# Pacing of the per-feature row gathers on the GpSimd queue with waits on the gathers' own completion semaphores

A Trainium2 kernel in raw Bass, reviewed for correctness before it was run.

## The reference

~~~python
import numpy as np
import jax
import jax.numpy as jnp
def _softmax(x, axis=-1):
    return jax.nn.softmax(x, axis=axis)
def _gelu(x):
    return jax.nn.gelu(x, approximate=True)
def _silu(x):
    return jax.nn.silu(x)
def _sigmoid(x):
    return jax.nn.sigmoid(x)
def _layernorm(x, axis=-1, eps=1e-05):
    m = jnp.mean(x, axis=axis, keepdims=True)
    v = jnp.var(x, axis=axis, keepdims=True)
    return (x - m) / jnp.sqrt(v + eps)
def _scatter_add(tgt, idx, src, axis=0):
    return tgt.at[idx].add(src)
def _segment_sum(src, seg, n):
    return jax.ops.segment_sum(src, seg, n)
kernel_name = 'mk_dlrm_tower_d1_rec_r8_f5af3c'
def setup_inputs(seed: int=0):
    np.random.seed(seed)
    _w = jnp.asarray
    def _rec_inputs():
        import jax
        import jax.numpy as jnp
        _tk = jax.random.key(seed)
        dense_ctx = jax.random.normal(jax.random.fold_in(_tk, 190), (2048, 16), jnp.float32)
        ids = jnp.stack([jax.random.randint(jax.random.fold_in(_tk, 200 + f), (2048,), 0, v, jnp.int32) for f, v in enumerate([1000, 1250, 1000, 1000, 1250, 1250, 125000, 12500, 1250, 12500, 1250, 1250, 1250, 1250, 1250, 12500, 1000, 12500, 1000, 12500, 1000, 1250, 12500, 1000, 1000, 1000, 1000])], axis=1)
        tbl_0 = 0.05 * jax.random.normal(jax.random.fold_in(_tk, 500 + 0), (1000, 128), jnp.float32)
        tbl_1 = 0.05 * jax.random.normal(jax.random.fold_in(_tk, 500 + 1), (1250, 128), jnp.float32)
        tbl_2 = 0.05 * jax.random.normal(jax.random.fold_in(_tk, 500 + 2), (1000, 128), jnp.float32)
        tbl_3 = 0.05 * jax.random.normal(jax.random.fold_in(_tk, 500 + 3), (1000, 128), jnp.float32)
        tbl_4 = 0.05 * jax.random.normal(jax.random.fold_in(_tk, 500 + 4), (1250, 128), jnp.float32)
        tbl_5 = 0.05 * jax.random.normal(jax.random.fold_in(_tk, 500 + 5), (1250, 128), jnp.float32)
        tbl_6 = 0.05 * jax.random.normal(jax.random.fold_in(_tk, 500 + 6), (125000, 128), jnp.float32)
        tbl_7 = 0.05 * jax.random.normal(jax.random.fold_in(_tk, 500 + 7), (12500, 128), jnp.float32)
        tbl_8 = 0.05 * jax.random.normal(jax.random.fold_in(_tk, 500 + 8), (1250, 128), jnp.float32)
        tbl_9 = 0.05 * jax.random.normal(jax.random.fold_in(_tk, 500 + 9), (12500, 128), jnp.float32)
        tbl_10 = 0.05 * jax.random.normal(jax.random.fold_in(_tk, 500 + 10), (1250, 128), jnp.float32)
        tbl_11 = 0.05 * jax.random.normal(jax.random.fold_in(_tk, 500 + 11), (1250, 128), jnp.float32)
        tbl_12 = 0.05 * jax.random.normal(jax.random.fold_in(_tk, 500 + 12), (1250, 128), jnp.float32)
        tbl_13 = 0.05 * jax.random.normal(jax.random.fold_in(_tk, 500 + 13), (1250, 128), jnp.float32)
        tbl_14 = 0.05 * jax.random.normal(jax.random.fold_in(_tk, 500 + 14), (1250, 128), jnp.float32)
        tbl_15 = 0.05 * jax.random.normal(jax.random.fold_in(_tk, 500 + 15), (12500, 128), jnp.float32)
        tbl_16 = 0.05 * jax.random.normal(jax.random.fold_in(_tk, 500 + 16), (1000, 128), jnp.float32)
        tbl_17 = 0.05 * jax.random.normal(jax.random.fold_in(_tk, 500 + 17), (12500, 128), jnp.float32)
        tbl_18 = 0.05 * jax.random.normal(jax.random.fold_in(_tk, 500 + 18), (1000, 128), jnp.float32)
        tbl_19 = 0.05 * jax.random.normal(jax.random.fold_in(_tk, 500 + 19), (12500, 128), jnp.float32)
        tbl_20 = 0.05 * jax.random.normal(jax.random.fold_in(_tk, 500 + 20), (1000, 128), jnp.float32)
        tbl_21 = 0.05 * jax.random.normal(jax.random.fold_in(_tk, 500 + 21), (1250, 128), jnp.float32)
        tbl_22 = 0.05 * jax.random.normal(jax.random.fold_in(_tk, 500 + 22), (12500, 128), jnp.float32)
        tbl_23 = 0.05 * jax.random.normal(jax.random.fold_in(_tk, 500 + 23), (1000, 128), jnp.float32)
        tbl_24 = 0.05 * jax.random.normal(jax.random.fold_in(_tk, 500 + 24), (1000, 128), jnp.float32)
        tbl_25 = 0.05 * jax.random.normal(jax.random.fold_in(_tk, 500 + 25), (1000, 128), jnp.float32)
        tbl_26 = 0.05 * jax.random.normal(jax.random.fold_in(_tk, 500 + 26), (1000, 128), jnp.float32)
        _rk = jax.random.fold_in(_tk, 7)
        W_top1 = 0.0521996 * jax.random.normal(jax.random.fold_in(_tk, 801), (367, 512), jnp.float32)
        W_top2 = 0.0441942 * jax.random.normal(jax.random.fold_in(_tk, 802), (512, 256), jnp.float32)
        W_top3 = 0.0625 * jax.random.normal(jax.random.fold_in(_tk, 803), (256, 1), jnp.float32)
        b_top1 = jnp.zeros((512,), jnp.float32)
        b_top2 = jnp.zeros((256,), jnp.float32)
        return (dense_ctx, ids, tbl_0, tbl_1, tbl_2, tbl_3, tbl_4, tbl_5, tbl_6, tbl_7, tbl_8, tbl_9, tbl_10, tbl_11, tbl_12, tbl_13, tbl_14, tbl_15, tbl_16, tbl_17, tbl_18, tbl_19, tbl_20, tbl_21, tbl_22, tbl_23, tbl_24, tbl_25, tbl_26, W_top1, b_top1, W_top2, b_top2, W_top3)
    dense_ctx, ids, tbl_0, tbl_1, tbl_2, tbl_3, tbl_4, tbl_5, tbl_6, tbl_7, tbl_8, tbl_9, tbl_10, tbl_11, tbl_12, tbl_13, tbl_14, tbl_15, tbl_16, tbl_17, tbl_18, tbl_19, tbl_20, tbl_21, tbl_22, tbl_23, tbl_24, tbl_25, tbl_26, W_top1, b_top1, W_top2, b_top2, W_top3 = _rec_inputs()
    def _L0_rec_setup():
        import jax, jax.numpy as jnp
        import numpy as np
        def _tri_indices(num_feas):
            return np.array([i * num_feas + j for j in range(1, num_feas) for i in range(j)], dtype=np.int32)
        key = jax.random.key(seed)
        batch, num_feas, embed_dim = (2048, 27, 128)
        inputs = jax.random.normal(key, (batch, num_feas, embed_dim), dtype=jnp.float32)
        return {'inputs': inputs, 'num_feas': num_feas}
    _L0_rec_all = _L0_rec_setup()
    _L0_rec_in = {k: v for k, v in _L0_rec_all.items() if k in ()}
    del _L0_rec_all
    return {'dense_ctx': dense_ctx, 'ids': ids, 'tbl_0': tbl_0, 'tbl_1': tbl_1, 'tbl_2': tbl_2, 'tbl_3': tbl_3, 'tbl_4': tbl_4, 'tbl_5': tbl_5, 'tbl_6': tbl_6, 'tbl_7': tbl_7, 'tbl_8': tbl_8, 'tbl_9': tbl_9, 'tbl_10': tbl_10, 'tbl_11': tbl_11, 'tbl_12': tbl_12, 'tbl_13': tbl_13, 'tbl_14': tbl_14, 'tbl_15': tbl_15, 'tbl_16': tbl_16, 'tbl_17': tbl_17, 'tbl_18': tbl_18, 'tbl_19': tbl_19, 'tbl_20': tbl_20, 'tbl_21': tbl_21, 'tbl_22': tbl_22, 'tbl_23': tbl_23, 'tbl_24': tbl_24, 'tbl_25': tbl_25, 'tbl_26': tbl_26, 'W_top1': W_top1, 'b_top1': b_top1, 'W_top2': W_top2, 'b_top2': b_top2, 'W_top3': W_top3}
def reference(dense_ctx, ids, tbl_0, tbl_1, tbl_2, tbl_3, tbl_4, tbl_5, tbl_6, tbl_7, tbl_8, tbl_9, tbl_10, tbl_11, tbl_12, tbl_13, tbl_14, tbl_15, tbl_16, tbl_17, tbl_18, tbl_19, tbl_20, tbl_21, tbl_22, tbl_23, tbl_24, tbl_25, tbl_26, W_top1, b_top1, W_top2, b_top2, W_top3):
    import jax
    import jax.numpy as jnp
    def _L0_rec_ref(inputs, num_feas):
        import jax, jax.numpy as jnp
        import numpy as np
        def _tri_indices(num_feas):
            return np.array([i * num_feas + j for j in range(1, num_feas) for i in range(j)], dtype=np.int32)
        dot = jnp.einsum('bnd,bmd->bnm', inputs, inputs)
        idx = jnp.asarray(_tri_indices(num_feas))
        flat = dot.reshape(inputs.shape[0], num_feas * num_feas)
        return flat[:, idx]
    e = jnp.stack([tbl_0[ids[:, 0]], tbl_1[ids[:, 1]], tbl_2[ids[:, 2]], tbl_3[ids[:, 3]], tbl_4[ids[:, 4]], tbl_5[ids[:, 5]], tbl_6[ids[:, 6]], tbl_7[ids[:, 7]], tbl_8[ids[:, 8]], tbl_9[ids[:, 9]], tbl_10[ids[:, 10]], tbl_11[ids[:, 11]], tbl_12[ids[:, 12]], tbl_13[ids[:, 13]], tbl_14[ids[:, 14]], tbl_15[ids[:, 15]], tbl_16[ids[:, 16]], tbl_17[ids[:, 17]], tbl_18[ids[:, 18]], tbl_19[ids[:, 19]], tbl_20[ids[:, 20]], tbl_21[ids[:, 21]], tbl_22[ids[:, 22]], tbl_23[ids[:, 23]], tbl_24[ids[:, 24]], tbl_25[ids[:, 25]], tbl_26[ids[:, 26]]], axis=1)
    z = _L0_rec_ref(e, 27)
    z = z.reshape(z.shape[0], -1)
    h = jnp.concatenate([z, dense_ctx], axis=1)
    h = jnp.maximum(h @ W_top1 + b_top1, 0.0)
    h = jnp.maximum(h @ W_top2 + b_top2, 0.0)
    y = h @ W_top3
    return y
_drawn_inputs = setup_inputs
def setup_inputs(seed=0):
    import zlib
    import numpy as np
    out = dict(_drawn_inputs(seed))
    spreads = {'b_top1': (0.0, 0.1), 'b_top2': (0.0, 0.1)}
    factors = {}
    for name, (base, spread) in spreads.items():
        noise = np.random.default_rng([zlib.crc32(name.encode()), seed]).standard_normal(out[name].shape)
        drawn = base * np.exp(spread * noise) if base else spread * noise
        out[name] = jnp.asarray(drawn.astype(out[name].dtype))
    for name, factor in factors.items():
        out[name] = (out[name] * factor).astype(out[name].dtype)
    return out
~~~

## The kernel before

This version passed the check below.

~~~python
from contextlib import ExitStack
import numpy as np
import concourse.bass as bass
from concourse import mybir
F32 = mybir.dt.float32
F32R = mybir.dt.float32r
I32 = mybir.dt.int32
ALU = mybir.AluOpType
ACT = mybir.ActivationFunctionType
P = 128
B, NF, D, CTX = 2048, 27, 128, 16
H1, H2 = 512, 256
TILES = 2
PAIRS = B // (TILES * P)
W = TILES * P
SIZES = [1000, 1250, 1000, 1000, 1250, 1250, 125000, 12500, 1250, 12500, 1250, 1250, 1250, 1250,
         1250, 12500, 1000, 12500, 1000, 12500, 1000, 1250, 12500, 1000, 1000, 1000, 1000]
MM_ROWS, CH = 1000, 8
MP = MM_ROWS // CH
NM = 8
MM_TABLES = [f for f in range(NF) if SIZES[f] == MM_ROWS][:NM]
GATHERED = [f for f in range(NF) if f not in MM_TABLES]
NG = len(GATHERED)
SLOTS = GATHERED + MM_TABLES
PARTS = 2
STAGES = 4
OH = 4
ACT_ONEHOTS = (5, 7)
LOOK_TABLES, TR_TABLES = 2, 4
TR = [range(a, min(a + TR_TABLES, NG)) for a in range(0, NG, TR_TABLES)]
NT = len(TR)
LATE = range(NM - TR_TABLES, NM)
class Jobs:
    def __init__(self, look, look_by_dve, tr):
        self.look, self.tr, self.all = look, tr, look + TILES * tr
        self.bank = [k % 2 for k in range(look)] + TILES * [0, 2, 3, 4, 5, 1][:tr]
        self.by_dve = look_by_dve + TILES * [k % 2 for k in range(tr)]
    def after_tile(self, t):
        return range(self.look + (t + 1) * self.tr)
EVERY = Jobs(NM // LOOK_TABLES, [0, 1, 0, 0], NT)
FINAL = Jobs((NM - len(LATE)) // LOOK_TABLES, [0, 1], NT + 1)
DVE_JOBS = sum(EVERY.by_dve)
ACT_JOBS = EVERY.all - DVE_JOBS
NJ = NF - 1
Q, G = 4, 32
GS = 8
STEPS = G // GS
SHIFTS, RUN = NF // 2, 9
PAIRS_CH = SHIFTS * RUN
KCH = NF // RUN
CTX_CH = [P - PAIRS_CH, CTX - (P - PAIRS_CH), 0]
K1 = [PAIRS_CH + n for n in CTX_CH]
JEXT = NF + SHIFTS
SLOT = 32
GM = (Q - 1) * SLOT + NF
MLP_JOBS = 6
BANKS = 2
N1, N2 = H1 // P, H2 // P
LAST_LAYERS = [("z", 0), ("h1", 0), ("z", 1), ("h2", 0), ("h1", 1), ("y", 0), ("h2", 1), ("y", 1)]
def first_layer_rows():
    rows = []
    for c in range(KCH):
        for s in range(1, SHIFTS + 1):
            for r in range(RUN):
                i = c * RUN + r
                a, b = sorted((SLOTS[i], SLOTS[(i + s) % NF]))
                rows.append(b * (b - 1) // 2 + a)
        rows += [NF * (NF - 1) // 2 + sum(CTX_CH[:c]) + k for k in range(CTX_CH[c])]
    return rows
def dlrm_tower(nc, ids, ids_mm, ident_in, dense_ctx, tables, W1, b1, W2, b2, W3, out):
    with ExitStack() as ctx:
        def sb(name, shape, dt):
            return ctx.enter_context(nc.sbuf_tensor(name, shape, dt))
        def ps(name, shape):
            return ctx.enter_context(nc.psum_tensor(name, shape, F32))
        def sem(name):
            return ctx.enter_context(nc.semaphore(name))
        def sb_view(tile, first, dims, start=0, count=P):
            full = tile[:]
            pitch = full.ap[0][0]
            return bass.AP(full.tensor, start * pitch + first, [[pitch, count], *dims])
        ident = sb("ident", [P, P], F32)
        row_of = sb("row_of", [P, CH], F32)
        row_of_i = sb("row_of_i", [P, CH], I32)
        w1_sb = sb("w1_sb", [P, KCH, H1], F32)
        w2_sb = sb("w2_sb", [P, N1, H2], F32)
        w3_sb = sb("w3_sb", [P, N2], F32)
        b1_sb = sb("b1_sb", [P, N1], F32)
        b2_sb = sb("b2_sb", [P, N2], F32)
        parts = sb("parts", [P, NM, PARTS, CH * D], F32R)
        idx = sb("idx", [P, TILES, NF], I32)
        rows = sb("rows", [P, TILES, NG, D], F32)
        late_rows = sb("late_rows", [P, TILES, len(LATE), D], F32)
        ids_b = sb("ids_b", [P, NM, W], I32)
        ids_f = sb("ids_f", [P, NM, W], F32)
        onehot = sb("onehot", [P, OH, CH, W], F32R)
        embT = sb("embT", [P, TILES, P, SLOT], F32)
        blocks = sb("blocks", [P, TILES, NJ, G], F32)
        turned = sb("turned", [P, TILES, JEXT * 32], F32)
        z = sb("z", [P, TILES, KCH, P], F32)
        zT = sb("zT", [P, KCH, W], F32)
        h1 = sb("h1", [P, N1, W], F32)
        h2 = sb("h2", [P, N2, W], F32)
        y = sb("y", [1, W], F32)
        stage = [turned[:, t, 0:CH * D] for t in range(TILES)] + [
            sb_view(h1, 0, [[1, CH * D]]), sb_view(blocks, 0, [[1, CH * D]])]
        emb_ps = [ps(f"emb_ps{k}", [P, 512]) for k in range(2)]
        gram_ps = [ps(f"gram_ps{k}", [P, 2, 512]) for k in range(2)]
        mlp_ps = [ps(f"mlp_ps{k}", [P, 512]) for k in range(2)]
        s_const = sem("s_const")
        s_w1 = sem("s_w1")
        s_stage = [sem(f"s_stage{k}") for k in range(STAGES)]
        s_high = sem("s_high")
        s_low = sem("s_low")
        s_rowi = sem("s_rowi")
        s_row = sem("s_row")
        s_pad = sem("s_pad")
        s_idx = [sem(f"s_idx{t}") for t in range(TILES)]
        s_idsb = sem("s_idsb")
        s_ids_a = sem("s_ids_a")
        s_conv_a = sem("s_conv_a")
        s_ctx = sem("s_ctx")
        s_rows = [[sem(f"s_rows{t}_{k}") for k in range(NT)] for t in range(TILES)]
        s_late = [sem(f"s_late{t}") for t in range(TILES)]
        pool_waited = sem("pool_waited")
        sp_waited = sem("sp_waited")
        s_ids = sem("s_ids")
        s_onehot = sem("s_onehot")
        s_away = sem("s_away")
        onehot_act = sem("onehot_act")
        emb_filled = sem("emb_filled")
        emb_act = sem("emb_act")
        emb_dve = sem("emb_dve")
        gram_filled = sem("gram_filled")
        gram_dve = sem("gram_dve")
        gram_act = sem("gram_act")
        s_turned = sem("s_turned")
        s_ext = sem("s_ext")
        s_z = sem("s_z")
        mlp_filled = sem("mlp_filled")
        mlp_moved = sem("mlp_moved")
        s_out = sem("s_out")
        def past(eng, s, value):
            if not (isinstance(value, int) and value <= 0):
                eng.wait_ge(s, value)
        def sweep(eng, body):
            body(0, True, False)
            with eng.Fori(1, PAIRS - 1) as p:
                body(p, False, False)
            body(PAIRS - 1, False, True)
        def emb_bank(jobs, job):
            bank = jobs.bank[job]
            return emb_ps[bank][:] if bank < 2 else gram_ps[bank // 2 - 1][:, bank % 2, :]
        def wait_moved(eng, p, jobs, job):
            by_dve = sum(jobs.by_dve[:job + 1])
            if jobs.by_dve[job]:
                eng.wait_ge(emb_dve, p * DVE_JOBS + by_dve)
            else:
                eng.wait_ge(emb_act, p * ACT_JOBS + job + 1 - by_dve)
        def lookup_views(k):
            return (sb_view(embT, NG + LOOK_TABLES * k, [[1, LOOK_TABLES], [SLOT, W]]),
                    emb_ps[k % 2][:].rearrange("d (f b) -> d f b", f=LOOK_TABLES))
        def row_views(jobs, t, k):
            n, slot = (len(TR[k]), TR[k][0]) if k < NT else (len(LATE), NG + LATE[0])
            return (sb_view(embT, t * P * SLOT + slot, [[1, n], [SLOT, P]]),
                    emb_bank(jobs, jobs.look + t * jobs.tr + k)[:, 0:n * P].rearrange("d (f b) -> d f b", f=n))
        def block_views(t, s, q):
            src = gram_ps[s % 2][q * 32:q * 32 + NF, :, 0:4 * Q * NJ].rearrange("i h (g c) -> i h g c", g=4)
            return (sb_view(blocks, t * NJ * G + GS * s, [[4, 2], [1, 4], [G, NJ]], q * 32, NF),
                    src[:, :, :, q * NJ:(q + 1) * NJ])
        block = ctx.enter_context(nc.Block())
        @block.sync
        def _(sp):
            def load_ids(p):
                src = ids_mm[:, bass.ts(p, W)]
                sp.dma_start(ids_b[:], src.partition_broadcast(P)).then_inc(s_idsb, 16)
            def load_first_ids(a, b, landed):
                sp.dma_start(ids_b[:, a:b, :], ids_mm[a:b, 0:W].partition_broadcast(P)).then_inc(landed, 16)
            def load_idx(p, t):
                sp.dma_start(idx[:, t, :], ids[bass.ts(p * TILES + t, P), :]).then_inc(s_idx[t], 16)
            def load_table(k):
                src = tables[MM_TABLES[k]].rearrange("(p c) d -> p (c d)", c=CH)
                sp.dma_start(stage[k % STAGES][0:MP, :], src).then_inc(s_stage[k % STAGES], 16)
            def store_y(p):
                sp.dma_start(out[bass.ts(p, W), :].rearrange("n o -> o n"), y[:]).then_inc(s_out, 16)
            sp.sem_inc(s_out, 16)
            load_idx(0, 0)
            load_idx(0, 1)
            load_first_ids(0, 2, s_ids_a)
            load_table(0)
            load_table(1)
            load_first_ids(2, NM, s_idsb)
            load_table(2)
            load_table(3)
            for k in range(STAGES, NM):
                sp.wait_ge(s_high, k - STAGES + 1)
                sp.wait_ge(s_low, k - STAGES + 1)
                load_table(k)
            sp.dma_start(ident[:], ident_in).then_inc(s_const, 16)
            for c in range(KCH):
                at = sum(K1[:c])
                sp.dma_start(w1_sb[0:K1[c], c, :], W1[at:at + K1[c], :]).then_inc(s_w1, 16)
            sp.dma_start(w2_sb[:], W2.rearrange("(k p) n -> p k n", p=P)).then_inc(s_const, 16)
            with nc.allow_non_contiguous_dma(reason="short vectors, once"):
                sp.dma_start(w3_sb[:], W3.rearrange("(k p) n -> p (k n)", p=P)).then_inc(s_const, 16)
                sp.dma_start(b1_sb[:], b1.rearrange("(k p) -> p k", p=P)).then_inc(s_const, 16)
                sp.dma_start(b2_sb[:], b2.rearrange("(k p) -> p k", p=P)).then_inc(s_const, 16)
            def body(p, first, last):
                if not last:
                    sp.wait_ge(s_ids, p + 1)
                    load_ids(p + 1)
                if first:
                    sp.wait_ge(s_pad, 1)
                past(sp, mlp_filled, (p - 1) * MLP_JOBS + TILES)
                src = dense_ctx[bass.ts(p, W), :].rearrange("(t p) c -> p t c", p=P)
                for c in range(KCH):
                    if CTX_CH[c]:
                        at = sum(CTX_CH[:c])
                        sp.dma_start(z[:, :, c, PAIRS_CH:PAIRS_CH + CTX_CH[c]], src[:, :, at:at + CTX_CH[c]]
                                     ).then_inc(s_ctx, 16)
                if not last:
                    for t in range(TILES):
                        for k in range(NT):
                            sp.wait_ge(s_rows[t][k], (p + 1) * 16 * len(TR[k]))
                            sp.sem_inc(sp_waited, 1)
                        load_idx(p + 1, t)
                if not first:
                    sp.wait_ge(mlp_moved, BANKS + p * MLP_JOBS)
                    store_y(p - 1)
            sweep(sp, body)
            sp.wait_ge(mlp_moved, BANKS + (PAIRS - 1) * MLP_JOBS + len(LAST_LAYERS))
            store_y(PAIRS - 1)
            sp.wait_ge(s_out, (PAIRS + 1) * 16)
        @block.gpsimd
        def _(pool):
            pool.iota(row_of_i[:], [[1, CH]], base=0, channel_multiplier=CH).then_inc(s_rowi, 1)
            def body(p, first, last):
                for t in range(TILES):
                    pool.wait_ge(s_idx[t], (p + 1) * 16)
                    for k in range(NT):
                        past(pool, emb_filled, (p - 1) * EVERY.all + EVERY.look + t * NT + k + 1)
                        pool.sem_inc(pool_waited, 1)
                        for n in TR[k]:
                            f = GATHERED[n]
                            pool.indirect_dma_start(rows[:, t, n, :], None, tables[f],
                                                    bass.IndirectOffsetOnAxis(idx[:, t, f:f + 1], 0)
                                                    ).then_inc(s_rows[t][k], 16)
                    if last:
                        for n, f in enumerate(LATE):
                            g = MM_TABLES[f]
                            pool.indirect_dma_start(late_rows[:, t, n, :], None, tables[g],
                                                    bass.IndirectOffsetOnAxis(idx[:, t, g:g + 1], 0)
                                                    ).then_inc(s_late[t], 16)
            sweep(pool, body)
        @block.scalar
        def _(act):
            def split_high(k):
                act.wait_ge(s_stage[k % STAGES], 16 * (k // STAGES + 1))
                nc.scalar.activation(parts[0:MP, k, 0, :], stage[k % STAGES][0:MP, :], ACT.Copy).then_inc(s_high, 1)
            def make_onehot(f):
                act.wait_ge(s_row, 1)
                act.wait_ge(s_ids, 1)
                act.wait_ge(emb_filled, (f - OH) // LOOK_TABLES + 1)
                for c in range(CH):
                    nc.scalar.activation(onehot[:, f % OH, c, :], ids_f[:, f, :], ACT.Abs,
                                         bias=row_of[:, c:c + 1], scale=-1.0).then_inc(s_away, 1)
                act.wait_ge(s_away, CH * (ACT_ONEHOTS.index(f) + 1))
                nc.scalar.activation(onehot[:, f % OH], onehot[:, f % OH].bitcast(F32), ACT.Relu,
                                     bias=1.0, scale=-1.0).then_inc(onehot_act, 1)
            def move_lookup(p, k):
                act.wait_ge(emb_filled, p * EVERY.all + k + 1)
                nc.scalar.activation(*lookup_views(k), ACT.Copy).then_inc(emb_act, 1)
            def move_rows(p, jobs, t, k):
                act.wait_ge(emb_filled, p * EVERY.all + jobs.look + t * jobs.tr + k + 1)
                nc.scalar.activation(*row_views(jobs, t, k), ACT.Copy).then_inc(emb_act, 1)
            def move_z(p, t):
                act.wait_ge(mlp_filled, p * MLP_JOBS + t + 1)
                nc.scalar.activation(zT[:, :, t * P:(t + 1) * P],
                                     mlp_ps[t][:, 0:KCH * P].rearrange("k (c b) -> k c b", c=KCH),
                                     ACT.Copy).then_inc(mlp_moved, 1)
            def bias_relu(dst, bias, p, job, ns):
                act.wait_ge(mlp_filled, p * MLP_JOBS + job + 1)
                for m, n in enumerate(ns):
                    last = nc.scalar.activation(dst[:, n, :], mlp_ps[job % 2][:, m * W:(m + 1) * W], ACT.Relu,
                                                bias=bias[:, n:n + 1])
                last.then_inc(mlp_moved, 1)
            def move_y(p):
                act.wait_ge(mlp_filled, (p + 1) * MLP_JOBS)
                act.wait_ge(s_out, (p + 1) * 16)
                nc.scalar.activation(y[:], mlp_ps[1][0:1, 0:W], ACT.Copy).then_inc(mlp_moved, 1)
            def keep_blocks(p, t, s):
                step = t * STEPS + s
                act.wait_ge(gram_filled, p * TILES * STEPS + step + 1)
                past(act, s_turned, (p - 1) * TILES + t + 1)
                for q in range(Q):
                    last = nc.scalar.activation(*block_views(t, s, q), ACT.Copy)
                last.then_inc(gram_act, 1)
            def last_layers(kind, t):
                job = LAST_LAYERS.index((kind, t))
                act.wait_ge(mlp_filled, (PAIRS - 1) * MLP_JOBS + job + 1)
                src, cols = mlp_ps[job % 2], bass.ts(t, P)
                if kind == "z":
                    done = nc.scalar.activation(zT[:, :, cols], src[:, 0:KCH * P].rearrange("k (c b) -> k c b", c=KCH),
                                                ACT.Copy)
                elif kind == "y":
                    if t == 0:
                        act.wait_ge(s_out, PAIRS * 16)
                    done = nc.scalar.activation(y[:, cols], src[0:1, 0:P], ACT.Copy)
                else:
                    dst, bias, count = (h1, b1_sb, N1) if kind == "h1" else (h2, b2_sb, N2)
                    for n in range(count):
                        done = nc.scalar.activation(dst[:, n, cols], src[:, bass.ts(n, P)], ACT.Relu,
                                                    bias=bias[:, n:n + 1])
                done.then_inc(mlp_moved, 1)
            def layers(p, step):
                if step == 0:
                    move_z(p, 1)
                elif step == 1:
                    act.wait_ge(s_const, 16 * 5)
                    bias_relu(h1, b1_sb, p, 2, (0, 1))
                    bias_relu(h1, b1_sb, p, 3, (2, 3))
                elif step == 2:
                    bias_relu(h2, b2_sb, p, 4, (0, 1))
                else:
                    move_y(p)
            act.sem_inc(mlp_moved, BANKS)
            for k in range(NM):
                if k == ACT_ONEHOTS[0]:
                    make_onehot(k)
                    move_lookup(0, 0)
                split_high(k)
            make_onehot(ACT_ONEHOTS[1])
            def body(p, first, last):
                jobs = FINAL if last else EVERY
                for k in range(EVERY.look):
                    if k < jobs.look and not jobs.by_dve[k] and not (first and k == 0):
                        move_lookup(p, k)
                    if not first and k < 2:
                        layers(p - 1, k)
                for t in range(TILES):
                    for k in range(jobs.tr):
                        if not jobs.by_dve[jobs.look + t * jobs.tr + k]:
                            move_rows(p, jobs, t, k)
                    if not first:
                        layers(p - 1, 2 + t)
                    for s in range(1, STEPS, 2):
                        if last and t and s == STEPS - 1:
                            last_layers("z", 0)
                        keep_blocks(p, t, s)
                if not last:
                    move_z(p, 0)
            sweep(act, body)
            for kind, t in LAST_LAYERS[1:]:
                last_layers(kind, t)
        @block.vector
        def _(dve):
            def split_low(k):
                dve.wait_ge(s_stage[k % STAGES], 16 * (k // STAGES + 1))
                dve.wait_ge(s_high, k + 1)
                nc.vector.tensor_tensor(parts[0:MP, k, 1, :], stage[k % STAGES][0:MP, :],
                                        parts[0:MP, k, 0, :].bitcast(F32), ALU.subtract).then_inc(s_low, 1)
            def convert_ids(p):
                dve.wait_ge(s_idsb, (p + 1) * 16)
                past(dve, s_onehot, p * NM - len(ACT_ONEHOTS))
                if isinstance(p, int) and p == 1:
                    dve.wait_ge(onehot_act, len(ACT_ONEHOTS))
                nc.vector.tensor_copy(ids_f[:], ids_b[:]).then_inc(s_ids, 1)
                dve.wait_ge(s_ids, p + 1)
            def make_onehot(p, k):
                if k >= OH:
                    dve.wait_ge(emb_filled, p * EVERY.all + (k - OH) // LOOK_TABLES + 1)
                else:
                    past(dve, emb_filled, (p - 1) * EVERY.all + (k + NM - OH) // LOOK_TABLES + 1)
                for c in range(CH):
                    last = nc.vector.tensor_scalar(onehot[:, k % OH, c, :], ids_f[:, k, :], row_of[:, c:c + 1], None,
                                                   ALU.is_equal)
                last.then_inc(s_onehot, 1)
            def move_lookup(p, k):
                dve.wait_ge(emb_filled, p * EVERY.all + k + 1)
                nc.vector.tensor_copy(*lookup_views(k)).then_inc(emb_dve, 1)
            def move_rows(p, jobs, t, k):
                dve.wait_ge(emb_filled, p * EVERY.all + jobs.look + t * jobs.tr + k + 1)
                nc.vector.tensor_copy(*row_views(jobs, t, k)).then_inc(emb_dve, 1)
            def keep_blocks(p, t, s):
                step = t * STEPS + s
                dve.wait_ge(gram_filled, p * TILES * STEPS + step + 1)
                for q in range(Q):
                    last = nc.vector.tensor_copy(*block_views(t, s, q))
                last.then_inc(gram_dve, 1)
            def turn(p, t):
                dve.wait_ge(gram_dve, (p * TILES + t + 1) * (STEPS // 2))
                dve.wait_ge(gram_act, (p * TILES + t + 1) * (STEPS // 2))
                past(dve, s_z, (p - 1) * TILES + t + 1)
                nc.vector.transpose(turned[:, t, 0:NJ * G], blocks[:, t, :, :].rearrange("p j g -> p (j g)")
                                    ).then_inc(s_turned, 1)
                dve.wait_ge(s_turned, p * TILES + t + 1)
                nc.vector.tensor_copy(turned[:, t, NF * 32:], turned[:, t, 0:SHIFTS * 32]).then_inc(s_ext, 1)
                base = t * JEXT * 32
                nc.vector.tensor_copy(sb_view(turned, base + NJ * 32 + NJ - SHIFTS, [[1, SHIFTS]]),
                                      sb_view(turned, base + (NJ - SHIFTS) * 32 + NJ, [[32, SHIFTS]])
                                      ).then_inc(s_ext, 1)
                dve.wait_ge(s_ext, (p * TILES + t + 1) * 2)
                past(dve, mlp_filled, (p - 1) * MLP_JOBS + t + 1)
                src = sb_view(turned, t * JEXT * 32 + 32, [[33 * RUN, KCH], [32, SHIFTS], [33, RUN]])
                dst = z[:, t, :, 0:PAIRS_CH].rearrange("b c (s r) -> b c s r", r=RUN)
                nc.vector.tensor_copy(dst, src).then_inc(s_z, 1)
            dve.memset(z[:, :, 1:, PAIRS_CH:], 0.0).then_inc(s_pad, 1)
            dve.wait_ge(s_rowi, 1)
            nc.vector.tensor_copy(row_of[:], row_of_i[:]).then_inc(s_row, 1)
            dve.memset(embT[:, :, :, NF:], 0.0).then_inc(s_pad, 1)
            dve.wait_ge(s_ids_a, 16)
            nc.vector.tensor_copy(ids_f[:, 0:2, :], ids_b[:, 0:2, :]).then_inc(s_conv_a, 1)
            dve.wait_ge(s_row, 1)
            dve.wait_ge(s_conv_a, 1)
            make_onehot(0, 0)
            split_low(0)
            make_onehot(0, 1)
            split_low(1)
            dve.wait_ge(s_idsb, 16)
            nc.vector.tensor_copy(ids_f[:, 2:, :], ids_b[:, 2:, :]).then_inc(s_ids, 1)
            dve.wait_ge(s_ids, 1)
            for k in range(2, NM):
                if k >= OH:
                    split_low(k)
                if k not in ACT_ONEHOTS:
                    make_onehot(0, k)
                if k < OH:
                    split_low(k)
                if k == LOOK_TABLES * 2:
                    move_lookup(0, 1)
            dve.wait_ge(s_low, NM)
            dve.memset(blocks[:], 0.0).then_inc(s_pad, 1)
            def body(p, first, last):
                jobs = FINAL if last else EVERY
                for k in range(EVERY.look):
                    if k < jobs.look and jobs.by_dve[k] and not first:
                        move_lookup(p, k)
                    if last:
                        continue
                    if not first and (k + 1) * LOOK_TABLES <= NM - OH:
                        for f in range(k * LOOK_TABLES, (k + 1) * LOOK_TABLES):
                            make_onehot(p, OH + f)
                    if k == 1:
                        convert_ids(p + 1)
                    if k == 2 and not first:
                        make_onehot(p + 1, 0)
                        make_onehot(p + 1, 1)
                for t in range(TILES):
                    for k in range(jobs.tr):
                        if jobs.by_dve[jobs.look + t * jobs.tr + k]:
                            move_rows(p, jobs, t, k)
                    if t:
                        turn(p, 0)
                    for s in range(0, STEPS, 2):
                        keep_blocks(p, t, s)
                        if first:
                            make_onehot(p + 1, (t * STEPS + s) // 2)
                        elif not last and s == 0:
                            make_onehot(p + 1, 2 + t)
                turn(p, 1)
            sweep(dve, body)
        @block.tensor
        def _(pe):
            def bank_free(p, jobs, job):
                bank = jobs.bank[job]
                if bank >= 2:
                    t = (job - jobs.look) // jobs.tr
                    past(pe, (gram_dve, gram_act)[bank // 2 - 1], (p * TILES + t) * (STEPS // 2))
                    return
                before = [j for j in range(job) if jobs.bank[j] == bank]
                if before:
                    wait_moved(pe, p, jobs, before[-1])
                elif not (isinstance(p, int) and p == 0):
                    wait_moved(pe, p - 1, EVERY, max(j for j in range(EVERY.all) if EVERY.bank[j] == bank))
            def lookup(p, k):
                bank_free(p, EVERY, k)
                for m in range(LOOK_TABLES):
                    f = k * LOOK_TABLES + m
                    if isinstance(p, int) and p == 0:
                        pe.wait_ge(s_high, f + 1)
                        if f in ACT_ONEHOTS:
                            pe.wait_ge(onehot_act, ACT_ONEHOTS.index(f) + 1)
                        else:
                            pe.wait_ge(s_onehot, sum(k not in ACT_ONEHOTS for k in range(f + 1)))
                    else:
                        pe.wait_ge(s_onehot, p * NM - len(ACT_ONEHOTS) + f + 1)
                    for part in range(PARTS):
                        if part and isinstance(p, int) and p == 0:
                            pe.wait_ge(s_low, f + 1)
                        for c in range(CH):
                            last = nc.tensor.matmul(emb_ps[k % 2][:, m * W:(m + 1) * W],
                                                    parts[0:MP, f, part, c * D:(c + 1) * D],
                                                    onehot[0:MP, f % OH, c, :],
                                                    start=(c == 0 and part == 0),
                                                    stop=(c == CH - 1 and part == PARTS - 1))
                last.then_inc(emb_filled, 1)
            def transpose_rows(p, jobs, t, k):
                job = jobs.look + t * jobs.tr + k
                bank_free(p, jobs, job)
                if k < NT:
                    pe.wait_ge(s_rows[t][k], (p + 1) * 16 * len(TR[k]))
                    gathered = [rows[:, t, n, :] for n in TR[k]]
                else:
                    pe.wait_ge(s_late[t], 16 * len(LATE))
                    gathered = [late_rows[:, t, n, :] for n in range(len(LATE))]
                for m, table_rows in enumerate(gathered):
                    done = nc.tensor.transpose(emb_bank(jobs, job)[:, m * P:(m + 1) * P], table_rows, ident[:])
                done.then_inc(emb_filled, 1)
            def gram(p, t, s):
                step = t * STEPS + s
                past(pe, (gram_dve, gram_act)[s % 2], p * (TILES * STEPS // 2) + step // 2)
                for g in range(GS):
                    four = embT[:, t, (GS * s + g) * Q:(GS * s + g + 1) * Q, :]
                    last = nc.tensor.matmul(gram_ps[s % 2][0:GM, g // 4, (g % 4) * Q * NJ:(g % 4 + 1) * Q * NJ],
                                            four.rearrange("d q f -> d (q f)")[:, 0:GM], four[:, :, 0:NJ],
                                            start=True, stop=True)
                last.then_inc(gram_filled, 1)
            def transpose_z(p, t):
                pe.wait_ge(s_z, p * TILES + t + 1)
                pe.wait_ge(s_ctx, (p + 1) * 16 * sum(n > 0 for n in CTX_CH))
                pe.wait_ge(mlp_moved, p * MLP_JOBS + t + 1)
                for c in range(KCH):
                    last = nc.tensor.transpose(mlp_ps[t][:, c * P:(c + 1) * P], z[:, t, c, :], ident[:])
                last.then_inc(mlp_filled, 1)
            def layers(p, step):
                base = p * MLP_JOBS
                if step == 0:
                    transpose_z(p, 1)
                elif step == 1:
                    pe.wait_ge(s_w1, 16 * KCH)
                    pe.wait_ge(s_const, 16 * 5)
                    for job in (2, 3):
                        pe.wait_ge(mlp_moved, BANKS + base + 2)
                        for m in range(2):
                            n = 2 * (job - 2) + m
                            for c in range(KCH):
                                last = nc.tensor.matmul(mlp_ps[job % 2][:, m * W:(m + 1) * W],
                                                        w1_sb[0:K1[c], c, n * P:(n + 1) * P], zT[0:K1[c], c, :],
                                                        start=(c == 0), stop=(c == KCH - 1))
                        last.then_inc(mlp_filled, 1)
                elif step == 2:
                    pe.wait_ge(mlp_moved, BANKS + base + 4)
                    for m in range(N2):
                        for n in range(N1):
                            last = nc.tensor.matmul(mlp_ps[0][:, m * W:(m + 1) * W],
                                                    w2_sb[:, n, m * P:(m + 1) * P], h1[:, n, :],
                                                    start=(n == 0), stop=(n == N1 - 1))
                    last.then_inc(mlp_filled, 1)
                else:
                    pe.wait_ge(mlp_moved, BANKS + base + 5)
                    for m in range(N2):
                        last = nc.tensor.matmul(mlp_ps[1][0:1, 0:W], w3_sb[:, m:m + 1], h2[:, m, :],
                                                start=(m == 0), stop=(m == N2 - 1))
                    last.then_inc(mlp_filled, 1)
            def last_layers(kind, t):
                job, cols = LAST_LAYERS.index((kind, t)), bass.ts(t, P)
                dst = mlp_ps[job % 2]
                source = {"h1": "z", "h2": "h1", "y": "h2"}.get(kind)
                before = max(job - BANKS, LAST_LAYERS.index((source, t)) if source else job - BANKS)
                pe.wait_ge(mlp_moved, BANKS + (PAIRS - 1) * MLP_JOBS + before + 1)
                if kind == "z":
                    pe.wait_ge(s_z, (PAIRS - 1) * TILES + t + 1)
                    if t == 0:
                        pe.wait_ge(s_ctx, PAIRS * 16 * sum(n > 0 for n in CTX_CH))
                    for c in range(KCH):
                        done = nc.tensor.transpose(dst[:, c * P:(c + 1) * P], z[:, t, c, :], ident[:])
                elif kind == "h1":
                    for n in range(N1):
                        for c in range(KCH):
                            done = nc.tensor.matmul(dst[:, bass.ts(n, P)], w1_sb[0:K1[c], c, n * P:(n + 1) * P],
                                                    zT[0:K1[c], c, cols], start=(c == 0), stop=(c == KCH - 1))
                elif kind == "h2":
                    for m in range(N2):
                        for n in range(N1):
                            done = nc.tensor.matmul(dst[:, bass.ts(m, P)], w2_sb[:, n, m * P:(m + 1) * P],
                                                    h1[:, n, cols], start=(n == 0), stop=(n == N1 - 1))
                else:
                    for m in range(N2):
                        done = nc.tensor.matmul(dst[0:1, 0:P], w3_sb[:, m:m + 1], h2[:, m, cols],
                                                start=(m == 0), stop=(m == N2 - 1))
                done.then_inc(mlp_filled, 1)
            def body(p, first, last):
                jobs = FINAL if last else EVERY
                for k in range(EVERY.look):
                    if k < jobs.look:
                        lookup(p, k)
                    if not first and k < 2:
                        layers(p - 1, k)
                if first:
                    pe.wait_ge(s_const, 16 * 5)
                    pe.wait_ge(s_pad, 3)
                for t in range(TILES):
                    for k in range(jobs.tr):
                        transpose_rows(p, jobs, t, k)
                    if not first:
                        layers(p - 1, 2 + t)
                    wait_moved(pe, p, jobs, max(j for j in jobs.after_tile(t) if jobs.by_dve[j]))
                    wait_moved(pe, p, jobs, max(j for j in jobs.after_tile(t) if not jobs.by_dve[j]))
                    for s in range(STEPS):
                        if last and t and s == STEPS - 1:
                            last_layers("z", 0)
                        gram(p, t, s)
                if not last:
                    transpose_z(p, 0)
            sweep(pe, body)
            for kind, t in LAST_LAYERS[1:]:
                last_layers(kind, t)
def kernel(**inputs):
    import concourse.bacc as bacc
    from concourse.bass_utils import run_bass_kernel_spmd
    nc = bacc.Bacc("TRN2", target_bir_lowering=False, num_devices=1)
    arrays = {}
    def give(name, a):
        a = np.ascontiguousarray(a)
        arrays[name] = a
        return nc.dram_tensor(name, a.shape, mybir.dt.from_np(a.dtype), kind="ExternalInput").ap()
    ids_in = np.asarray(inputs["ids"]).reshape(B // P, Q, G, NF).transpose(0, 2, 1, 3).reshape(B, NF)
    ids = give("in_ids", ids_in)
    ids_mm = give("in_ids_mm", ids_in[:, MM_TABLES].T)
    ident = give("in_ident", np.eye(P, dtype=np.float32))
    dense_ctx = give("in_dense_ctx", inputs["dense_ctx"])
    tables = [give(f"in_tbl_{f}", inputs[f"tbl_{f}"]) for f in range(NF)]
    W1 = give("in_W_top1", np.asarray(inputs["W_top1"])[first_layer_rows()])
    b1, W2, b2, W3 = (give(f"in_{n}", inputs[n]) for n in ("b_top1", "W_top2", "b_top2", "W_top3"))
    out = nc.dram_tensor("out", (B, 1), F32, kind="ExternalOutput").ap()
    dlrm_tower(nc, ids, ids_mm, ident, dense_ctx, tables, W1, b1, W2, b2, W3, out)
    r = run_bass_kernel_spmd(nc, [arrays], core_ids=[0])
    return r.results[0]["out"]
~~~

## The change

The change limits how many indirect gathers the GpSimd queue has outstanding. Before starting the gather of feature slot `n`, the queue waits until the gather three places earlier has landed, so about three row gathers are in flight at a time. The position is carried across the two batch tiles and across loop trips. It reuses the `s_rows[t][k]` semaphores that TensorE already waits on, so no new semaphore, buffer or data path is needed.

~~~diff
--- before.py
+++ after.py
@@ -233,16 +233,23 @@
             sp.wait_ge(s_out, (PAIRS + 1) * 16)
         @block.gpsimd
         def _(pool):
             pool.iota(row_of_i[:], [[1, CH]], base=0, channel_multiplier=CH).then_inc(s_rowi, 1)
+            def row_landed(p, t, n, back):
+                before, m = (p, n - back) if n >= back else (p if t else p - 1, NG + n - back)
+                tile = t if n >= back else TILES - 1 - t
+                k = m // TR_TABLES
+                past(pool, s_rows[tile][k], before * 16 * len(TR[k]) + 16 * (m % TR_TABLES + 1))
             def body(p, first, last):
                 for t in range(TILES):
                     pool.wait_ge(s_idx[t], (p + 1) * 16)
                     for k in range(NT):
                         past(pool, emb_filled, (p - 1) * EVERY.all + EVERY.look + t * NT + k + 1)
                         pool.sem_inc(pool_waited, 1)
                         for n in TR[k]:
                             f = GATHERED[n]
+                            row_landed(p, t, n, 3)
+                            pool.sem_inc(pool_waited, 1)
                             pool.indirect_dma_start(rows[:, t, n, :], None, tables[f],
                                                     bass.IndirectOffsetOnAxis(idx[:, t, f:f + 1], 0)
                                                     ).then_inc(s_rows[t][k], 16)
                     if last:
~~~

## The check

The check is the build for the chip, then a run in the instruction-level simulator with its race detector on. The run must end, and the outputs must be finite and agree with the reference within bounds. The ways it can end:

A. it passes
B. a data race: two accesses to the same memory (SBUF, PSUM or DRAM) that nothing orders, a PSUM bank conflict among them
C. a semaphore race: a wait that different increments can meet, or an increment or clear that is not ordered with a wait and can change what the wait sees
D. deadlock or hang: instructions wait on each other for ever, whether the build finds the cycle, the simulator stops, or the run times out
E. NaN or inf turns up in an output or on the way
F. wrong values: finite, but they differ from the reference by more than the check allows
G. a read of memory that was never written or still holds another tile's data, or an access out of bounds
H. the build refuses the kernel: no space, an operand or instruction that the hardware rules do not allow, or a check of the builder such as low-precision accumulation
I. the chip stops the program with an error

## The review, before the run

**Scope.** Only the GpSimd stream changes. `row_landed(p, t, n, 3)` and one `pool.sem_inc(pool_waited, 1)` now precede every gather into `rows`. No address, shape, dtype or arithmetic changes.

**Indices.** Eight of the 1000-row tables go to the matmul path, so `NG` is 19. `TR` has groups of 4, 4, 4, 4 and 3, and `NT` is 5. For `n >= 3` the target is `m = n - 3` in the same tile and trip. For `n < 3` it is `m = 16..18`, group 4 of the other tile: tile 0 of trip `p` when `t` is 1, tile 1 of trip `p - 1` when `t` is 0. That is the true issue order, apart from the late gathers.

**First trip.** With `p = 0, t = 0`, the values for `n = 0, 1, 2` are -48+16, -48+32 and -48+48, that is -32, -16 and 0. `past` skips all three. At `p = 1` they are 16, 32 and 48, which the three increments of trip 0 can reach.

**Deadlock.** Each new wait names gathers that the same queue has already issued, and those complete without further help from any engine. The `s_idx` and `emb_filled` waits stay as they were, so no new cycle appears. `pool_waited` reaches 80 + 304 = 384. The `s_rows` semaphores are never cleared and end at 512 or 384.

**Data ordering.** TensorE still waits for the whole group with `pe.wait_ge(s_rows[t][k], (p + 1) * 16 * len(TR[k]))`, and SP does the same before `load_idx`. Reuse of `rows` is still gated by `emb_filled`, and reuse of `idx` by the full-group waits. Nothing reads `rows` on the strength of the new waits. `late_rows` uses `s_late` and is untouched.

**Least trusted: intermediate values of a semaphore shared by several gathers.** All gathers of one group use `.then_inc(s_rows[t][k], 16)`. Take `n = 3`, `p = 0`, `t = 0`. Gathers 0, 1 and 2 have been issued with nothing ordering their completions. All three increment `s_rows[0][0]`, and the new wait is for 16.

The wait is meant to say that gather 0 has landed. Gather 1 or gather 2 can supply the 16 just as well, and so can a mix of engine completions from all three. The Trainium skill's DMA page says the increment is sixteen separate +1 writes from independent engines, and that two DMAs in flight on one semaphore can satisfy a wait meant for the first.

Issuing from one queue does not repair this, because nothing orders completions across the 16 engines. At `n = 4` the wait is for 32 with four gathers issued to that semaphore, so any two can meet it. At `n = 5` it is for 48, which any three can meet. Only `n = 6`, waiting for all 64, is unambiguous. Group 4 behaves the same: the next tile's `n = 0` waits for 16 of 48 while slots 16 to 18 may all be in flight.

The earlier version never did this. Each `s_rows` wait covered a whole group, `s_stage` has one semaphore per buffer, and `s_ids_a` is separate from `s_idsb`. Counts such as `s_const` are waited on only in full. The next trip could not add to an `s_rows` semaphore until TensorE had consumed the previous group.

A wrong release here would only loosen the pacing, so values should stay right. The check runs a race detector, though, and a wait that interchangeable increments can meet is a fault whether or not data depends on it. The way to a pass is that the detector treats completions of one software queue as ordered.

**Build and numerics.** The wait expressions have the same form as the existing `(p + 1) * 16 * len(TR[k])`. More scalar expressions on GpSimd is a small build risk. Numerics are unchanged.

Chances: A 0.20, B 0.02, C 0.72, D 0.02, E 0.00, F 0.01, G 0.01, H 0.02, I 0.00.

Forecast: C.

## The result

The version failed with a semaphore race.

~~~text
SemaphoreRace: Pool (I-222) waits for semaphore $117 s_rows0_0 >= 16, which can be met by Pool (I-212) (incremented it to 16) and also by Pool (I-220) (incremented it to 48): on hardware the wait may pass after either.
~~~

## Why

**The fault.** Every gather of a group signals the same semaphore, through `).then_inc(s_rows[t][k], 16)`. The new helper waits on partial counts of it: `past(pool, s_rows[tile][k], before * 16 * len(TR[k]) + 16 * (m % TR_TABLES + 1))`. A partial count says how many +1 writes have arrived. It does not say which gather they came from.

**The message, counted out.** A wait for 16 on `s_rows0_0` needs `before = 0`, `m = 0`, `tile = 0` and `k = 0`. Only the call with `p = 0`, `t = 0`, `n = 3` gives that.

- The calls for `n = 0, 1, 2` of that tile produce -32, -16 and 0, and `past` emits nothing for them.
- The first wait the helper emits is therefore the one in front of the gather of slot 3. That is I-222.
- Slots 0, 1 and 2 have been issued by then, each adding 16 to `s_rows0_0`.
- I-212 took the count to 16 and fits slot 0. I-220 took it to 48 and fits slot 2.

The wait was placed to mean "slot 0 has landed". No wait separates the three gathers from one another, and sharing the GpSimd queue does not order their completions. Slot 2's increment can satisfy the wait as well as slot 0's, which is what the tool reports.

**The rest of the family.** By the same arithmetic `n = 4` waits for 32 of 64 and `n = 5` for 48 of 64. Of the helper's waits on `s_rows0_0` in that trip, only `n = 6`, at 64 of 64, needs every increment issued so far. In group 4 the next tile's `n = 0` and `n = 1` wait for 16 and 32 of 48, and `n = 2` waits for all 48. The message names only the first wait. That the others would be refused is arithmetic, not a result.

**What has no part in it.** The added `pool.sem_inc(pool_waited, 1)` and the choice of `tile` and `before` across tiles and trips are not involved. That indexing follows the issue order of the gathers into `rows` correctly. The full-group waits of TensorE and SP are also sound: `(p + 1) * 16 * len(TR[k])` and its SP counterpart need every increment of the trip. They stood in the version that passed.

**Repair.** None is shown. The smallest one the evidence supports, not run, is to pace by whole groups. Remove the per-row `row_landed` call. Before the first gather of group `k`, let GpSimd wait for the previous group's full count: `(p + 1) * 16 * len(TR[k - 1])` on `s_rows[t][k - 1]`, or, when `k` is 0, the full count of group 4 of the tile issued just before: `(p + 1) * 16 * len(TR[NT - 1])` on `s_rows[0][NT - 1]` when `t` is 1, and `p * 16 * len(TR[NT - 1])` on `s_rows[1][NT - 1]` when `t` is 0, which is nothing in the first trip.

No proper subset of the increments issued by then can meet such a wait. GpSimd issues the following trip's increments itself, after the wait. This removes the ambiguity rather than hiding it, and leaves at most four row gathers outstanding, the late gathers apart.

Keeping a distance of exactly three could be had with a semaphore per slot of each tile, so that each wait has one possible source. TensorE and SP would then wait on each of them. That is not run either, and whether enough semaphores are free has not been counted.

**Not settled.** The run stopped at this message, so nothing shows whether a later fault exists or whether the output values were right. Whether the pacing helps speed is also not shown.

## On a chip

The ambiguity is real on a chip: the Trainium skill's DMA page says each gather's 16 arrives as separate +1 writes from independent engines, and that DMAs in flight on one semaphore can satisfy a wait meant for the first. By the code the harm stops at looser pacing, since TensorE still waits for a whole group before it reads `rows`, and SP for all groups of a tile before it overwrites `idx`. Counting partial increments, up to six gathers into `rows` could be outstanding instead of three. No access relies on that number, so by the code no wrong values follow from it.

## The review in hindsight

The review forecast C and named the very wait the tool reported: `n = 3`, `p = 0`, `t = 0`, value 16 on `s_rows[0][0]`.

The deciding step was to list what could have incremented that semaphore by then: "Gathers 0, 1 and 2 have been issued with nothing ordering their completions." It then asked whether 16 identifies gather 0, and found that it does not.

It also separated two questions that are easily merged. It showed that no data depends on the new waits, and still held that a wait which interchangeable increments can meet is a fault. The contrast with the earlier `s_rows` waits, each of which covered a whole group, explained why the version before had passed with the same shared semaphores.

One open point, whether the detector might treat completions from one software queue as ordered, was stated as the way to a pass. The run closed it against that.

## What to carry to other kernels

When a change adds a wait on an existing DMA semaphore, list every DMA that may be issued to it before the wait passes and compare the sum of their increments with the awaited value. If the value is less than that sum and nothing orders the DMAs, the wait does not say which one landed, even when all were issued from one queue. Wait for the full sum, or give each transfer in flight its own semaphore. A semaphore that is sound for "the whole group is here" cannot be reused for "the first of the group is here" while nothing orders the group's transfers.
